# A change to a kernel

A Trainium2 kernel in Tile. Each change is traced through the code before it is run; then its result is given, and at the end why.

## The inputs

From the reference program:

~~~python
kernel_name = 'mk_conv_attn_hybrid_d2_conv_nhwc256_8cb289'
~~~

The reference program's inputs, by name, type and shape:

~~~text
x: float32 [8, 32, 32, 256]
L0_conv_conv_w: float32 [3, 3, 256, 192]
L0_conv_conv_b: float32 [192]
L0_conv_qkv_w: float32 [256, 192]
L0_conv_qkv_b: float32 [192]
L0_conv_attn_w: float32 [64, 64]
L0_conv_attn_b: float32 [64]
L0_conv_key_rel_w: float32 [63, 8]
L0_conv_key_rel_h: float32 [63, 8]
L1_attn_W_q: float32 [256, 128]
L1_attn_W_k: float32 [256, 128]
L1_attn_W_v: float32 [256, 128]
L1_attn_W_o: float32 [128, 256]
L1_attn_b_o: float32 [256]
L1_ffn_Wr: float32 [256, 8]
L1_ffn_br: float32 [8]
L1_ffn_W1: float32 [8, 256, 512]
L1_ffn_b1: float32 [8, 512]
L1_ffn_W2: float32 [8, 512, 256]
L1_ffn_b2: float32 [8, 256]
L1_ffn_gamma: float32 [256]
L1_ffn_beta: float32 [256]
~~~

## The kernel

This version passes the check below. Parts that the changes do not touch are left out, as marked.

~~~python
import math
from collections import deque
from contextlib import ExitStack
import concourse.bass as bass
import concourse.tile as tile
from concourse import mybir
from concourse._compat import with_exitstack
from concourse.masks import make_identity
FP = mybir.dt.float32
FR = mybir.dt.float32r
I32 = mybir.dt.int32
AF = mybir.ActivationFunctionType
ALU = mybir.AluOpType
AX = mybir.AxisListType
PSUM = bass.MemoryType.PSUM
P = 128
B, HH, WW, C = 8, 32, 32, 256
S = HH * WW
NT = S // P
KC = C // P
NH, DH, DK = 8, 8, 64
HG = 4
NG = NH // HG
CO = C - DK
U = 128
E, F = 8, 512
NF = F // P
TOPK = 2
IB = 256
R_M, R_Y = 32, 96
NIB = IB // P
GSIZE = 8
# ... lines 33 to 59 left out
):
# ... lines 61 to 63 left out
    const = ctx.enter_context(tc.tile_pool(name="const", bufs=1))
# ... lines 65 to 69 left out
    ident = const.tile([P, P], FP, tag="ident", name="ident")
# ... lines 71 to 82 left out
        nc.scalar.activation(y, y, AF.Exp, scale=-0.5)
# ... lines 84 to 87 left out
    def layer_stats(pool, st, mv, n, eps):
        for i in range(n):
            nc.vector.bn_aggr(mv[:, i, :], st[:, i : i + 1, :])
        rsqrt(pool, mv[:, 0:n, 1], eps)
    with ExitStack() as ph:
# ... lines 93 to 99 stand in the diff
        def load_image(b):
            t = work.tile([P, NT, C], FP, tag="T", name="T", bufs=2)
            for g in range(2):
                nc.sync.dma_start(
                    out=t[:, 4 * g : 4 * g + 4, :], in_=xt[b, g * 512 : g * 512 + 512].rearrange("(p k) c -> p k c", k=4)
                )
# ... lines 106 to 124 stand in the diff
        rawc = rawc.rearrange("p (a b n) -> p b a n", a=3, b=3)
        convw = wp.tile([P, 6, 3 * KC, CO], FP, tag="convw", name="convw")
        cw = convw.rearrange("p j (a k) o -> p j a (k o)", k=KC)
        nc.scalar.mul(cw[:, 0], rawc[:, 0], 0.25)
# ... lines 129 to 148 left out
        for kc in range(KC):
# ... lines 150 to 156 left out
        kqb = wp.tile([P, 1], FP, tag="kqb", name="kqb")
        nc.vector.tensor_copy(kqb, pkb[:, 0:1])
        kqs = wp.tile([P, 1], FP, tag="kqs", name="kqs")
# ... lines 160 to 168 left out
        wqkv1 = wp.tile([P, 3, KC, U], FP, tag="wqkv1", name="wqkv1")
# ... lines 170 to 177 left out
        gavg = wp.tile([P, P // GSIZE, GSIZE], FP, tag="gavg", name="gavg")
# ... lines 179 to 181 left out
        gavg = gavg.rearrange("p g d -> p (g d)")
# ... lines 183 to 188 left out
        rel = []
        M = 2 * HH - 1
        for n, table in (("h", key_rel_h), ("w", key_rel_w)):
# ... lines 192 to 198 left out
            tab = pt_tile(f"tab{n}")
            base, bd = tab[:, 0:M], tab[:, 512 : 512 + M * HG]
            nc.vector.tensor_copy(base, pt[:, 0:M])
            if n == "w":
# ... lines 203 to 205 left out
                base = steps
# ... lines 207 to 215 left out
        bhs, bws = rel
        KM = wp.tile([P, NH, S], FR, tag="KM", name="KM")
# ... lines 218 to 231 left out
        KMb = KM.bitcast(FP)
# ... lines 233 to 235 left out
        vkh = vk[:, :, 0 : NH * (DH + 1)].rearrange("p j (h d) -> p j h d", d=DH + 1)
        nc.gpsimd.memset(vkh[:, :, :, DH : DH + 1], 1.0)
        kds = [drw.tile([2, DK, S], FP, tag=f"kd{i}", name=f"kd{i}") for i in range(2)]
        fds = [[drw.tile([96 * HG, S], FP, tag=f"fd{i}{g}", name=f"fd{i}{g}") for g in range(NG)] for i in range(2)]
        fys = [[drw.tile([2, P, S], FP, tag=f"fy{i}{g}", name=f"fy{i}{g}") for g in range(NG)] for i in range(2)]
# ... lines 241 to 247 left out
        class Fill:
# ... lines 249 to 256 left out
            def send(self, us):
                self.step()
                self.left += us
                while self.dense and self.left > 0:
                    cost = next(self.dense[0], None)
                    if cost is None:
                        self.dense.popleft()
                    else:
                        self.left -= cost
                        self.owed -= cost
                self.left = min(self.left, 0.0)
            def add(self, work, cost):
                self.dense.append(work)
                self.owed += cost
            def finish(self):
                while self.chains or self.dense:
                    self.send(1e9)
# ... lines 274 to 302 stand in the diff
            nc.vector.tensor_tensor(dm, dm, var, ALU.add)
# ... lines 304 to 339 stand in the diff
            kd = kds[b % 2]
# ... lines 341 to 347 stand in the diff
                        pv[:, j, :],
                        lhsT=base[kc][:, j * P : (j + 1) * P],
                        rhs=qkvw[:, kc, 2 * DK : 3 * DK],
# ... lines 351 to 364 stand in the diff
                [base[kc].rearrange("p (y q k) -> p k y q", q=NQ, k=4)[:, r] for kc in range(KC)] for r in range(4)
            )
            def inner(j, kc, q=slice(0, NQ)):
                return V[j][:, kc, NQ : NQ + HH * NQ].rearrange("p (y q) -> p y q", q=NQ)[:, :, q]
            def dve(out, a, f, b, op=ALU.add):
                nc.vector.scalar_tensor_tensor(out, a, f, b, ALU.mult, op)
            def pool(out, a, b, op):
                nc.gpsimd.tensor_tensor(out, a, b, op)
# ... lines 373 to 402 stand in the diff
                for i in range(4):
                    nc.sync.dma_start(
                        out=qs.bitcast(FP)[32 * i : 32 * i + 32, g],
                        in_=kqb_[DK + 32 * g : DK + 32 * g + 32, i // 2, :],
                    )
            fd = fds[b % 2]
            for g in range(NG):
                for c in range(2):
                    nc.sync.dma_start(
                        out=fd[g].rearrange("(l c p) s -> c p l s", c=2, p=32)[c, :, 0:2],
                        in_=kqb_[DK + 32 * g : DK + 32 * g + 32],
                    )
            for g in range(NG):
                nc.gpsimd.tensor_copy(
# ... lines 417 to 437 stand in the diff
                        rhs=src[:, :, i * 32 : (i + 1) * 32],
# ... lines 439 to 471 stand in the diff
            for i, j in enumerate(pair):
                for dy in range(3):
                    for kc in range(KC):
# ... lines 475 to 487 left out
            else:
# ... lines 489 to 498 left out
                else:
                    for k in range(4):
                        nc.vector.scalar_tensor_tensor(
                            Tg[:, k], sd[k % 2], float(2**k), Tg[:, k], ALU.mult, ALU.add
                        )
            yield 0.36
        class Unit:
# ... lines 506 to 512 stand in the diff
                    nc.sync.dma_start(out=self.Fb[0 : R_M + 64, a], in_=fd[:, :, cols])
                for l in range(2):
                    r = R_Y + 16 * l
                    for a in range(2):
                        nc.sync.dma_start(
# ... lines 518 to 554 stand in the diff
                        out=self.Fb[R_M : R_M + 33 : 32, :, h],
                        in_=mb.bitcast(FP)[h : 2 * HG : HG].unsqueeze(1).to_broadcast([2, 2, 512]),
                    )
            def weigh(self, j, hl):
                if j not in self.pts:
                    self.pts[j] = pt_tile("PT").rearrange("p (h s) -> p h s", h=HG)
                st = st_tile("st")
                nc.tensor.matmul(
                    st,
                    lhsT=KM[:, self.g * HG + hl, j * P : (j + 1) * P],
                    rhs=self.F[:, j // 4, hl, :],
                    start=True,
# ... lines 567 to 573 stand in the diff
                for hl in range(HG):
                    nc.tensor.matmul(
                        self.po[32 * hl : 32 * hl + 32, :],
                        lhsT=vk[:, j, (self.g * HG + hl) * (DH + 1) : (self.g * HG + hl) * (DH + 1) + 32],
                        rhs=pt[:, hl, :],
                        start=j == 0,
                        stop=j == NT - 1,
                    )
                if j == NT - 1:
# ... lines 583 to 589 stand in the diff
                        self.os[:, i : 512 : 4],
                        ident,
                    )
                pav = pa.rearrange("p (i h c) -> p i h c", i=4, h=HG)
                rc = work.tile([P, 4, HG, 1], FP, tag="rc", name="rc")
                nc.vector.reciprocal(rc, pav[:, :, :, DH : DH + 1])
                nc.vector.tensor_tensor(
                    at[:, self.half * 4 : self.half * 4 + 4, self.g * 32 : self.g * 32 + 32].rearrange(
                        "p i (h d) -> p i h d", d=DH
                    ),
                    pav[:, :, :, 0:DH],
                    rc.to_broadcast([P, 4, HG, DH]),
                    ALU.mult,
# ... lines 603 to 661 stand in the diff
                        pv[:, j, :],
                        lhsT=sec.nT[:, kc, t * P : (t + 1) * P],
                        rhs=wqkv1[:, 2, kc, :],
                        start=kc == 0,
                        stop=kc == KC - 1,
                    )
# ... lines 668 to 756 stand in the diff
                    self.turn()
            def turn(self):
                blk, i, pr = self.scored.pop(0)
                for c in range(2):
                    tp = st_tile("tp").rearrange("p (j t) -> p j t", j=4)
# ... lines 762 to 764 left out
                    dst = blk.pt[:, c * 4 : c * 4 + 4, i * P : (i + 1) * P]
# ... lines 766 to 773 left out
            def drain(self, ahead):
                while self.scored:
                    self.turn()
                    ahead(2)
                while self.turned:
                    self.turned.pop(0).finish()
# ... lines 780 to 830 stand in the diff
                            pa[:, i, :], lhsT=os[:, i * P : (i + 1) * P], rhs=wo, start=True, stop=True
                        )
                    for i in range(NIB):
# ... lines 834 to 837 left out
                for i in range(NIB):
                    it = ib * NIB + i
                    att.scores(blk, i, sec.qk[:, 0, it * P : (it + 1) * P], sec.qk[:, 1], blk.rs, 1.0 / math.sqrt(U))
# ... lines 841 to 847 stand in the diff
            layer_stats(work, sums.pop(b), mv2[:, b], NT, 1e-5)
            shift = work.tile([P, 2, NT], FP, tag="shift", name="shift")
            nc.vector.tensor_tensor(shift[:, 0, :], mv2[:, b, :, 0], mv2[:, b, :, 1], ALU.mult)
# ... lines 851 to 863 stand in the diff
            yield None
# ... lines 865 to 871 stand in the diff
                )
            nc.vector.tensor_copy(meanT[:, :, b], pmt[:, 0:KC])
            del T[b]
            yield None
        with tc.manual_schedule():
            nc.scalar.preload_act_table_set(LNEXP)
# ... lines 878 to 898 stand in the diff
    fw = ctx.enter_context(tc.tile_pool(name="fw", bufs=2))
    work = ctx.enter_context(tc.tile_pool(name="fwork", bufs=2))
    ps_t = ctx.enter_context(tc.tile_pool(name="ps_t", bufs=2, space=PSUM))
# ... lines 902 to 922 left out
        return small.tile(shape, FP, tag=name, name=name)
    plog = ps_t.tile([P, 512], FP, tag="t", name="plog")
    for kc in range(KC):
# ... lines 926 to 933 left out
        nc.scalar.activation(dst, d, AF.Exp, accum_out=s)
# ... lines 935 to 1007 left out
    def load_image(b):
        t = work.tile([P, NT, C], FP, tag="T2", name="T2")
        nc.sync.dma_start(out=t, in_=Td[b])
        return t
# ... lines 1012 to 1027 left out
    nxt = load_experts(0)
    tn = load_image(0)
    for b in range(B):
        ws, Tb = nxt, tn
        if b + 1 < B:
            tn = load_image(b + 1)
            nxt = load_experts(b + 1)
# ... lines 1035 to 1040 left out
        for kc in range(KC):
            for q in range(2):
                tp = ps_t.tile([P, 4, P], FP, tag="t", name="tp2")
                for j in range(4):
                    nc.tensor.transpose(tp[:, j, :], n2[:, q * 4 + j, kc * P : (kc + 1) * P], ident)
                dst = n2T[:, kc, q * 512 : (q + 1) * 512]
                src = tp.rearrange("p j t -> p (j t)")
# ... lines 1048 to 1052 left out
        for q in range(2):
# ... lines 1054 to 1069 left out
            st = work.tile([P, 4, 6], FP, tag="fst", name="fst")
            mv = work.tile([P, 4, 2], FP, tag="fmv", name="fmv")
# ... lines 1072 to 1124 left out
def kernel(**inputs):
# ... lines 1126 to 1132 left out
    for name in _INS:
        a = _np.ascontiguousarray(inputs[name])
        arrays[f"in_{name}_dram"] = a
        args.append(nc.dram_tensor(f"in_{name}_dram", a.shape, _mybir.dt.from_np(a.dtype), kind="ExternalInput").ap())
    for i, (shape, dtype) in enumerate(_OUTS):
        dt = _mybir.dt.from_np(_np.dtype(dtype))
        args.append(nc.dram_tensor(f"out_{i}_dram", shape, dt, kind="ExternalOutput").ap())
# ... lines 1140 to 1143 left out
~~~

## The check

Each version is built for the chip and then run in the instruction-level simulator with its race detector on. The run must end, and the outputs must be finite and agree with the reference within bounds. A version can fail by a data race, a semaphore race, a deadlock, NaN or inf, wrong values, a read of memory that it has not written, or a refusal by the build. The simulator fills memory that was never written with NaN and refuses most reads of bytes that still belong to an earlier tile. Tile gives a tile its slot at its first write; tiles of one tag take their slots in the order in which the code first writes them, while other ready work may be reordered; a deadlock over slots is found when the kernel is built.

## Change 1, to the kernel above

~~~diff
--- before.py
+++ after.py
@@ -93,7 +93,7 @@
         wp = ph.enter_context(tc.tile_pool(name="wp", bufs=1))
         work = ph.enter_context(tc.tile_pool(name="work", bufs=1))
         drw = ph.enter_context(tc.tile_pool(name="drw", bufs=1, space=bass.MemoryType.DRAM))
-        ps_lg = ph.enter_context(tc.tile_pool(name="ps_lg", bufs=2, space=PSUM))
+        ps_lg = ph.enter_context(tc.tile_pool(name="ps_lg", bufs=4, space=PSUM))
         ps_st = ph.enter_context(tc.tile_pool(name="ps_st", bufs=2, space=PSUM))
         ps_mi = ph.enter_context(tc.tile_pool(name="ps_mi", bufs=1, space=PSUM))
         ps_po = ph.enter_context(tc.tile_pool(name="ps_po", bufs=1, space=PSUM))
@@ -106,19 +106,21 @@
             return t
         T = {0: load_image(0)}
         def lg_tile(name):
-            return ps_lg.tile([P, 2, 512], FP, tag="lg", name=name)
+            return ps_lg.tile([P, 512], FP, tag="lg", name=name)
         def st_tile(name):
             return ps_st.tile([P, 512], FP, tag="st", name=name)
         def mi_tile(name):
             return ps_mi.tile([P, 512], FP, tag="mi", name=name)
         def pt_tile(name, dt=FP):
             return work.tile([P, 2048], dt, tag="pt", name=name, bufs=3)
-        def f_tile(name, dt=FR):
-            return work.tile([P, 2, HG, 512], dt, tag="F", name=name, bufs=3)
+        def f_tile(name, place, dt=FR):
+            return work.tile([P, 2, HG, 512], dt, tag=f"F{place}", name=name)
+        def b_tile(name, dt=FP):
+            return work.tile([P, S], dt, tag="b", name=name, bufs=3)
         qkvw = wp.tile([P, KC, 3 * DK], FP, tag="qkvw", name="qkvw")
         raww = pt_tile("raww")[:, 0 : KC * 3 * DK].rearrange("p (k o) -> p k o", k=KC)
         nc.scalar.dma_start(out=raww, in_=qkv_w.rearrange("(k p) o -> p k o", p=P))
-        rawc = f_tile("rawc", FP).rearrange("p a h s -> p (a h s)")[:, 0 : 9 * KC * CO]
+        rawc = f_tile("rawc", 2, FP).rearrange("p a h s -> p (a h s)")[:, 0 : 9 * KC * CO]
         nc.scalar.dma_start(
             out=rawc.rearrange("p (m o) -> p m o", o=CO), in_=conv_w.rearrange("a b (k p) o -> p (a b k) o", p=P)
         )
@@ -274,29 +276,24 @@
         fill = Fill()
         ready = {}
         def normalise(b):
-            st = work.tile([P, KC, 2, 6], FP, tag="gst", name="gst")
-            mv = work.tile([P, KC, 2], FP, tag="gmv", name="gmv")
-            def turned(kc):
+            st = work.tile([P, KC, 2, 6], FP, tag="lst", name="gst")
+            mv = work.tile([P, KC, 2], FP, tag="lmv", name="gmv")
+            def turned(kc, g):
                 tp = lg_tile("tpx")
-                for j in range(NT):
-                    nc.tensor.transpose(
-                        tp[:, j // 4, j % 4 : 512 : 4],
-                        T[b][:, j, kc * P : (kc + 1) * P],
-                        ident,
-                    )
+                for k in range(4):
+                    nc.tensor.transpose(tp[:, k:512:4], T[b][:, 4 * g + k, kc * P : (kc + 1) * P], ident)
                 return tp
             for kc in range(KC):
-                tp = turned(kc)
-                for q in range(2):
-                    nc.vector.bn_stats(st[:, kc, q, :], tp[:, q, :])
+                for g in range(2):
+                    nc.vector.bn_stats(st[:, kc, g, :], turned(kc, g))
+                    yield None
                 nc.vector.bn_aggr(mv[:, kc, :], st[:, kc].rearrange("p q s -> p (q s)"))
-                yield None
             mean, var = mv[:, :, 0:1], mv[:, :, 1:2]
             yield None
             pm = lg_tile("pm")
-            nc.tensor.matmul(pm[:, 0, 0:KC], lhsT=gavg, rhs=mv[:, :, 0], start=True, stop=True)
+            nc.tensor.matmul(pm[:, 0:KC], lhsT=gavg, rhs=mv[:, :, 0], start=True, stop=True)
             gm = work.tile([P, KC, 1], FP, tag="gm", name="gm")
-            nc.vector.tensor_copy(gm[:, :, 0], pm[:, 0, 0:KC])
+            nc.vector.tensor_copy(gm[:, :, 0], pm[:, 0:KC])
             dm = work.tile([P, KC, 1], FP, tag="dm", name="dm")
             nc.vector.tensor_tensor(dm, mean, gm, ALU.subtract)
             nc.vector.tensor_tensor(dm, dm, dm, ALU.mult)
@@ -304,36 +301,40 @@
             yield None
             yield None
             pv = lg_tile("pv")
-            nc.tensor.matmul(pv[:, 0, 0:KC], lhsT=gavg, rhs=dm[:, :, 0], start=True, stop=True)
+            nc.tensor.matmul(pv[:, 0:KC], lhsT=gavg, rhs=dm[:, :, 0], start=True, stop=True)
             gr = work.tile([P, KC], FP, tag="gr", name="gr")
-            nc.vector.tensor_copy(gr, pv[:, 0, 0:KC])
+            nc.vector.tensor_copy(gr, pv[:, 0:KC])
             rsqrt(work, gr, 1e-5)
-            base = [
-                work.tile([P, S], FP, tag="v1", name="base"),
-                work.tile([P, S], FP, tag="pr", name="base", bufs=2),
-            ]
-            for kc in range(KC):
-                tp = turned(kc)
-                nc.vector.tensor_scalar(
-                    base[kc], tp.rearrange("p a s -> p (a s)"), gm[:, kc, :], gr[:, kc : kc + 1], ALU.subtract, ALU.mult
-                )
-                yield None
+            for _ in range(3):
+                yield None
+            base = [b_tile("base") for kc in range(KC)]
+            for g in range(2):
+                for kc in range(KC):
+                    nc.vector.tensor_scalar(
+                        base[kc][:, g * 512 : g * 512 + 512],
+                        turned(kc, g),
+                        gm[:, kc, :],
+                        gr[:, kc : kc + 1],
+                        ALU.subtract,
+                        ALU.mult,
+                    )
+                    yield None
             nc.gpsimd.tensor_tensor(T[b], T[b], l0b.to_broadcast([P, NT, C]), ALU.add)
-            kq = work.tile([P, S], FP, tag="pr", name="kq", bufs=2)
+            kq = b_tile("kq")
             kqh = work.tile([P, 2, S], FR, tag="kqh", name="kqh")
             kqb_ = kqh.bitcast(FP)
-            pk = lg_tile("pk")
             for q in range(2):
+                pk = lg_tile("pk")
                 for kc in range(KC):
                     nc.tensor.matmul(
-                        pk[:, q, :],
+                        pk,
                         lhsT=qkvw[:, kc, 0 : 2 * DK],
                         rhs=base[kc][:, 512 * q : 512 * (q + 1)],
                         start=kc == 0,
                         stop=kc == KC - 1,
                     )
                 c = slice(q * 512, (q + 1) * 512)
-                nc.vector.tensor_scalar(kq[:, c], pk[:, q, :], kqb, kqs, ALU.add, ALU.mult)
+                nc.vector.tensor_scalar(kq[:, c], pk, kqb, kqs, ALU.add, ALU.mult)
                 nc.scalar.copy(kqh[:, 0, c], kq[:, c])
                 nc.gpsimd.tensor_tensor(kqh[:, 1, c], kq[:, c], kqh[:, 0, c], ALU.subtract)
                 yield None
@@ -341,7 +342,10 @@
             nc.sync.dma_start(out=kd.rearrange("l p s -> p l s"), in_=kqb_[0:DK])
             ready[b] = kqb_
             yield None
-            pv = lg_tile("pvv")[:, 0].rearrange("p (j c) -> p j c", c=DK)
+            while b > 0 and (done[b - 1] < NT or not may_query.get(b)):
+                yield None
+            qs, qx = queries(b)
+            pv = mi_tile("pvv").rearrange("p (j c) -> p j c", c=DK)
             for j in range(NT):
                 for kc in range(KC):
                     nc.tensor.matmul(
@@ -351,14 +355,19 @@
                         start=kc == 0,
                         stop=kc == KC - 1,
                     )
-                if j == 3:
+                if j % 2:
                     yield None
             v0[b] = work.tile([P, NT, DK], FP, tag="v0", name="v0")
             nc.vector.tensor_tensor(v0[b], pv, vb.unsqueeze(1).to_broadcast([P, NT, DK]), ALU.add)
             yield None
-            while b > 0 and done[b - 1] < NT:
-                yield None
             yield from combine(b, base)
+            yield from features(b, qs, qx)
+            yield None
+            yield None
+            yield None
+            units[b, 0] = Unit(b, 0)
+            yield None
+        may_query, units = {}, {}
         v0 = {}
         def combine(b, base):
             d0, d1, d2, d3 = (
@@ -373,30 +382,30 @@
             for kc in range(KC):
                 dve(inner(5, kc), d1[kc], -4.0, d3[kc])
                 dve(inner(0, kc), d0[kc], -4.0, d2[kc])
-            for kc in range(KC):
                 pool(inner(1, kc), inner(5, kc), inner(0, kc), ALU.add)
                 pool(inner(2, kc), inner(5, kc), inner(0, kc), ALU.subtract)
-            for kc in range(KC):
                 pool(inner(0, kc), d3[kc], d1[kc], ALU.subtract)
                 pool(inner(5, kc), d2[kc], d0[kc], ALU.subtract)
+                yield None
             done[b] = 0
             fill.add(convolve_pair(b, 0, (1, 2)), 12 * 0.36)
             yield None
+            yield None
             h, t = slice(1, NQ), slice(0, NQ - 1)
             for kc in range(KC):
-                yield None
                 dve(inner(3, kc), inner(5, kc), 2.0, inner(0, kc))
                 dve(inner(4, kc), inner(5, kc), -2.0, inner(0, kc))
+                yield None
                 dve(inner(5, kc), inner(5, kc), -4.0, d2[kc], ALU.subtract)
                 dve(inner(0, kc), d1[kc], -4.0, inner(0, kc))
                 dve(inner(0, kc, h), d3[kc][:, :, t], 4.0, inner(0, kc, h))
                 pool(inner(5, kc, t), inner(5, kc, t), d0[kc][:, :, h], ALU.add)
+                yield None
             for g, pair in ((0, (3, 4)), (0, (0, 5)), (1, (1, 2)), (1, (3, 4)), (1, (0, 5))):
                 fill.add(convolve_pair(b, g, pair), 12 * 0.36)
-            yield None
         def queries(b):
             kqb_ = ready.pop(b)
-            scr = f_tile("scr").rearrange("p w h s -> p (w h s)")
+            scr = f_tile("scr", b % 2).rearrange("p w h s -> p (w h s)")
             qs = scr[:, 0 : 2 * S].rearrange("p (g s) -> p g s", g=NG)
             qx = scr[:, 2 * S : 4 * S].rearrange("p (g s) -> p g s", g=NG)
             for g in range(NG):
@@ -417,21 +426,18 @@
                     qx[:, g].rearrange("p (x y) -> p y x", y=HH), qs[:, g].rearrange("p (y x) -> p y x", x=WW)
                 )
             return qs, qx
-        def keys(b):
+        def keys(b, g):
+            hs = slice(g * HG, (g + 1) * HG)
             for i in range(4):
                 nc.sync.dma_start(
-                    out=KMb[8 * i : 8 * i + 8], in_=kds[b % 2][i % 2].rearrange("(d h) s -> d h s", h=NH)
+                    out=KMb[8 * i : 8 * i + 8, hs],
+                    in_=kds[b % 2][i % 2].rearrange("(d h) s -> d h s", h=NH)[:, hs],
                 )
         def features(b, qs, qx):
-            turned = [
-                work.tile([P, 2, S], FR, tag="kqh", name="rel"),
-                pt_tile("rel", FR).rearrange("p (l s) -> p l s", l=2),
-            ]
-            for which, half in ((1, 0), (1, 1), (0, 0), (0, 1)):
-                pr = lg_tile("prel").rearrange("p a (i g s) -> p (a i) g s", g=NG, s=32)
-                tab, src = ((bhs, qs), (bws, qx))[which]
-                for n in range(16):
-                    i = half * 16 + n
+            def piece(tab, src, q):
+                pr = lg_tile("prel").rearrange("p (i g s) -> p i g s", g=NG, s=32)
+                for n in range(8):
+                    i = q * 8 + n
                     nc.tensor.matmul(
                         pr[:, n],
                         lhsT=tab[:, (WW - 1 - i) * HG : (2 * WW - 1 - i) * HG],
@@ -439,33 +445,39 @@
                         start=True,
                         stop=True,
                     )
-                    if n == 7:
-                        yield None
-                if which == 0:
-                    rows = pt_tile("rel", FR).rearrange("p (g l s) -> p g l s", g=NG, l=2)
+                return pr
+            for q in range(4):
+                pr = piece(bhs, qs, q).rearrange("p i g s -> p g i s")
+                r = b_tile("rel", FR).rearrange("p (l g s) -> p l g s", l=2, g=NG)
+                hi, lo = (r[:, l].rearrange("p g (i s) -> p g i s", s=32) for l in range(2))
+                nc.scalar.copy(hi, pr)
+                nc.vector.tensor_tensor(lo, pr, hi, ALU.subtract)
                 for g in range(NG):
-                    if which == 0:
-                        ps = pr[:, :, g, :]
-                        hi, lo = (rows[:, g, l].rearrange("p (y x) -> p y x", x=WW) for l in range(2))
-                    else:
-                        ps = pr[:, :, g, :].rearrange("p x y -> p y x")
-                        hi, lo = (
-                            turned[g][:, l].rearrange("p (y x) -> p y x", x=WW)[:, :, half * 16 : half * 16 + 16]
-                            for l in range(2)
-                        )
+                    nc.sync.dma_start(
+                        out=fys[b % 2][g][:, :, q * 256 : q * 256 + 256].rearrange("l p s -> p l s"),
+                        in_=r.bitcast(FP)[:, :, g],
+                    )
+                yield None
+            whole = work.tile([P, 2, S], FR, tag="kqh", name="rel")
+            turned = [[whole[:, l] for l in range(2)], [b_tile("rel", FR) for l in range(2)]]
+            for q in range(4):
+                pr = piece(bws, qx, q)
+                for g in range(NG):
+                    ps = pr[:, :, g].rearrange("p x y -> p y x")
+                    hi, lo = (t.rearrange("p (y x) -> p y x", x=WW)[:, :, q * 8 : q * 8 + 8] for t in turned[g])
                     nc.scalar.copy(hi, ps)
                     nc.vector.tensor_tensor(lo, ps, hi, ALU.subtract)
-                    if which == 0:
-                        nc.sync.dma_start(
-                            out=fys[b % 2][g][:, :, half * 512 : half * 512 + 512].rearrange("l p s -> p l s"),
-                            in_=rows.bitcast(FP)[:, g],
-                        )
-                    elif half == 1:
-                        tb = turned[g].bitcast(FP)
-                        dst = fds[b % 2][g][R_M * HG : (R_M + 64) * HG].rearrange("(l p) s -> p l s", p=P)
-                        for p in (slice(HG, 64), slice(64, P)):
-                            nc.sync.dma_start(out=dst[p], in_=tb[p])
-                yield None
+                if q < 3:
+                    yield None
+            for g in range(NG):
+                dst = fds[b % 2][g][R_M * HG : (R_M + 64) * HG].rearrange("(l p) s -> p l s", p=P)
+                for p in (slice(HG, 64), slice(64, P)):
+                    if g == 0:
+                        nc.sync.dma_start(out=dst[p], in_=whole.bitcast(FP)[p])
+                    else:
+                        for l in range(2):
+                            nc.sync.dma_start(out=dst[p, l], in_=turned[g][l].bitcast(FP)[p])
+            yield None
         done = {}
         def convolve_pair(b, g, pair):
             pc = mi_tile("pc")[:, 0 : 2 * CO].rearrange("p (j o) -> p j o", j=2)
@@ -506,7 +518,7 @@
             def __init__(self, b, n):
                 self.half, self.g = divmod(n, NG)
                 g, cols = self.g, slice(self.half * 512, self.half * 512 + 512)
-                self.F = f_tile("F")
+                self.F = f_tile("F", 2 if n == 3 else (b + n) % 2)
                 self.Fb = self.F.bitcast(FP)
                 fd = fds[b % 2][g].rearrange("(r h) s -> r h s", h=HG)
                 for a in range(2):
@@ -518,37 +530,40 @@
                             out=self.Fb[r : r + 16, a],
                             in_=fys[b % 2][g][l, 64 * a : 64 * a + 64, cols].rearrange("(i h) s -> i h s", h=HG),
                         )
-                self.mx = work.tile([P, 4, HG], FP, tag="mx", name="mx", bufs=2)
-                self.scored = 0
+                self.mx = work.tile([P, 2, 4, HG], FP, tag="mx", name="mx", bufs=2)
+                self.scored = self.gathered = 0
                 self.pts = {}
                 self.po = None
             def score(self):
-                i, hl = divmod(self.scored, HG)
+                n, a = divmod(self.scored, 2)
+                i, hl = divmod(n, HG)
                 self.scored += 1
                 lg = lg_tile("lg")
-                for a in range(2):
-                    nc.tensor.matmul(
-                        lg[:, a, :],
-                        lhsT=self.F[:, a, hl, i * P : (i + 1) * P],
-                        rhs=KM[:, self.g * HG + hl, a * 512 : (a + 1) * 512],
-                        start=True,
-                        stop=True,
-                    )
-                nc.vector.tensor_reduce(
-                    self.mx[:, i, hl : hl + 1], lg.rearrange("p a s -> p (a s)"), AX.X, ALU.max, negate=True
+                nc.tensor.matmul(
+                    lg,
+                    lhsT=self.F[:, a, hl, i * P : (i + 1) * P],
+                    rhs=KM[:, self.g * HG + hl, a * 512 : (a + 1) * 512],
+                    start=True,
+                    stop=True,
                 )
+                nc.vector.tensor_reduce(self.mx[:, a, i, hl : hl + 1], lg, AX.X, ALU.max, negate=True)
             def fold(self):
+                assert self.scored == 32
+                m = self.mx[:, 0]
+                nc.vector.tensor_tensor(m, m, self.mx[:, 1], ALU.min)
                 mh = work.tile([P, 4, 2, HG], FR, tag="mh", name="mh", bufs=2)
-                nc.vector.tensor_copy(mh[:, :, 0, :], self.mx)
-                nc.vector.tensor_tensor(mh[:, :, 1, :], self.mx, mh[:, :, 0, :], ALU.subtract)
-                pm = lg_tile("pmx")[:, 0, :]
+                nc.vector.tensor_copy(mh[:, :, 0, :], m)
+                nc.vector.tensor_tensor(mh[:, :, 1, :], m, mh[:, :, 0, :], ALU.subtract)
+                self.mh = mh
+            def fold_in(self):
+                pm = lg_tile("pmx")
                 for i in range(4):
                     nc.tensor.transpose(
                         pm[0:8, i * P : (i + 1) * P],
-                        mh.bitcast(FP)[:, i].rearrange("p l h -> p (l h)"),
+                        self.mh.bitcast(FP)[:, i].rearrange("p l h -> p (l h)"),
                         ident,
                     )
-                mb = work.tile([8, 512], FR, tag="aT", name="mb")
+                mb = work.tile([8, 512], FR, tag="os", name="mb")
                 nc.vector.tensor_copy(mb, pm[0:8])
                 for h in range(HG):
                     nc.sync.dma_start(
@@ -567,7 +582,8 @@
                     stop=True,
                 )
                 nc.scalar.activation(self.pts[j][:, hl, :], st, AF.Exp)
-            def gather(self, j):
+            def gather(self):
+                j, self.gathered = self.gathered, self.gathered + 1
                 if self.po is None:
                     self.po = ps_po.tile([P, 512], FP, tag="po", name="po")
                 pt = self.pts.pop(j)
@@ -583,7 +599,7 @@
                     self.os = work.tile([P, 512], FP, tag="os", name="os")
                     nc.scalar.copy(self.os, self.po)
             def settle(self, at):
-                pa = lg_tile("pa")[:, 0, :]
+                pa = lg_tile("pa")
                 for i in range(4):
                     nc.tensor.transpose(
                         pa[:, i * P : (i + 1) * P],
@@ -603,59 +619,64 @@
                 )
         class Second:
             def __init__(self, b):
-                big = f_tile("nqk", FP).rearrange("p w h s -> p (w h s)")
+                big = f_tile("nqk", 2, FP).rearrange("p w h s -> p (w h s)")
                 self.nT = big[:, 0 : 2 * S].rearrange("p (k s) -> p k s", k=KC)
                 self.qk = big[:, 2 * S : 4 * S].rearrange("p (i s) -> p i s", i=2)
-                self.v = work.tile([P, NT, U], FP, tag="v1", name="v1")
-        def project(b, at, sec, half, gaps):
+                self.v = b_tile("v1").rearrange("p (t u) -> p t u", u=U)
+        def project(b, sec, half, gaps):
             ts = range(half * 4, half * 4 + 4)
             cols = slice(half * 512, (half + 1) * 512)
+            at = ats[b]
             tp = lg_tile("tpa")
             for j, t in enumerate(ts):
-                nc.tensor.transpose(tp[0:DK, 0, j * P : (j + 1) * P], at[:, t, :], ident)
+                nc.tensor.transpose(tp[0:DK, j * P : (j + 1) * P], at[:, t, :], ident)
             aT = work.tile([DK, 512], FP, tag="aT", name="aT")
-            nc.vector.tensor_copy(aT, tp[0:DK, 0, :])
+            nc.vector.tensor_copy(aT, tp[0:DK])
             for _ in range(gaps[0]):
                 yield None
-            assert done[b] >= half * 4 + 4
-            pp = lg_tile("pp")[:, 0, 0 : 4 * DK].rearrange("p (t c) -> p t c", c=DK)
+            assert done[b] == NT
+            pp = lg_tile("pp")[:, 0 : 4 * DK].rearrange("p (t c) -> p t c", c=DK)
             for j in range(4):
                 nc.tensor.matmul(pp[:, j, :], lhsT=aT[:, j * P : (j + 1) * P], rhs=aw, start=True, stop=True)
             Th = T[b][:, half * 4 : half * 4 + 4]
             nc.vector.tensor_tensor(Th[:, :, CO:C], pp, Th[:, :, CO:C], ALU.add)
             st = work.tile([P, 4, 6], FP, tag="lst", name="lst")
             mv = work.tile([P, 4, 2], FP, tag="lmv", name="lmv")
+            yield None
             for j in range(4):
                 nc.vector.bn_stats(st[:, j, :], Th[:, j, :])
+                if j % 2:
+                    yield None
             layer_stats(work, st, mv, 4, 1e-5)
             for _ in range(gaps[1]):
                 yield None
-            tps = lg_tile("tpn")
+            tps = [lg_tile("tpn") for kc in range(KC)]
             for j in range(4):
                 n = work.tile([P, 2 * CO], FP, tag="n", name="n", bufs=2)[:, 0:C]
                 nc.vector.tensor_scalar(n, Th[:, j, :], mv[:, j, 0:1], mv[:, j, 1:2], ALU.subtract, ALU.mult)
                 for kc in range(KC):
-                    nc.tensor.transpose(tps[:, kc, j * P : (j + 1) * P], n[:, kc * P : (kc + 1) * P], ident)
+                    nc.tensor.transpose(tps[kc][:, j * P : (j + 1) * P], n[:, kc * P : (kc + 1) * P], ident)
                 nc.gpsimd.tensor_tensor(Th[:, j, :], Th[:, j, :], n, ALU.add)
             for kc in range(KC):
                 if kc == 0:
-                    nc.vector.tensor_copy(sec.nT[:, kc, cols], tps[:, kc, :])
+                    nc.vector.tensor_copy(sec.nT[:, kc, cols], tps[kc])
                 else:
-                    nc.scalar.copy(sec.nT[:, kc, cols], tps[:, kc, :])
+                    nc.scalar.copy(sec.nT[:, kc, cols], tps[kc])
             nc.gpsimd.tensor_tensor(Th, Th, bo.to_broadcast([P, 4, C]), ALU.add)
             for _ in range(gaps[2]):
                 yield None
-            pq = lg_tile("pq")
             for i in range(2):
+                pq = lg_tile("pq")
                 for kc in range(KC):
                     nc.tensor.matmul(
-                        pq[:, i, :], lhsT=wqkv1[:, i, kc, :], rhs=sec.nT[:, kc, cols], start=kc == 0, stop=kc == KC - 1
+                        pq, lhsT=wqkv1[:, i, kc, :], rhs=sec.nT[:, kc, cols], start=kc == 0, stop=kc == KC - 1
                     )
                 if i == 0:
-                    nc.vector.tensor_copy(sec.qk[:, i, cols], pq[:, i, :])
+                    nc.vector.tensor_copy(sec.qk[:, i, cols], pq)
                 else:
-                    nc.scalar.copy(sec.qk[:, i, cols], pq[:, i, :])
-            pv = lg_tile("pv1")[:, 0, :].rearrange("p (j u) -> p j u", u=U)
+                    nc.scalar.copy(sec.qk[:, i, cols], pq)
+                yield None
+            pv = lg_tile("pv1").rearrange("p (j u) -> p j u", u=U)
             for j, t in enumerate(ts):
                 for kc in range(KC):
                     nc.tensor.matmul(
@@ -668,89 +689,106 @@
             nc.scalar.copy(sec.v[:, half * 4 : half * 4 + 4, :], pv)
             yield None
         NU = 2 * NG
-        LAG = 2
-        def first_layer(b, units):
-            at = work.tile([P, NT, DK], FP, tag="at", name="at")
-            if b > 0:
-                fill.chains.append(token_mean(b - 1))
-            sec = None
+        def take_values(b):
+            nc.gpsimd.tensor_copy(vkh[:, :, :, 0:DH], v0.pop(b).rearrange("p j (h d) -> p j h d", d=DH))
+        def fetch(b):
+            T[b] = load_image(b)
+            for _ in range(4):
+                yield None
+        def pace(b, s, p):
+            if done.get(b, NT) < NT:
+                left, later = 4 * (15 - s) - p, 5.0 if s < NT else 0.0
+            else:
+                left, later = 4 * (32 - s + 15) - p, 5.0
+            return max(fill.owed - later, 0.0) / max(left, 1)
+        ats = {}
+        def settle(b, n):
+            if n == 0:
+                ats[b] = work.tile([P, NT, DK], FP, tag="at", name="at")
+            units[b, n].settle(ats[b])
+        def first_layer(b):
             more = b + 1 < B
-            lead = NT + LAG
-            for s in range(units[0].scored // 2, NU * NT + lead + 1):
-                u, j = divmod(s, NT)
-                w, k = divmod(s - lead, NT)
-                g, l = divmod(s - lead - 1, NT)
-                score, weigh = u < NU, 0 <= w < NU
-                if s % NT == 0 and 0 < u <= NU:
-                    units[u - 1].fold()
-                    if u < NU - 1:
-                        units.append(Unit(b, u + 1))
-                if s == 12 and more:
-                    T[b + 1] = load_image(b + 1)
-                    fill.chains.append(normalise(b + 1))
-                if s == 3 * NT + 4:
-                    sec = Second(b)
-                    fill.chains.append(project(b, at, sec, 0, (2, 4, 2)))
-                if s == 4 * NT + 3 and more:
-                    while b + 1 not in ready:
+            for s in range(NU * NT):
+                n, j = divmod(s, NT)
+                unit = units[b, n]
+                nxt = (b, n + 1) if n + 1 < NU else (b + 1, 0) if more else None
+                if s == 0:
+                    if b > 0:
+                        keys(b, 1)
+                elif s == NT:
+                    units[b, 2] = Unit(b, 2)
+                    if b > 0:
+                        while fill.chains:
+                            fill.send(0.4)
+                        second_layer(b - 1, sec, [units[b, 0].gather, lambda: settle(b, 0)], units[b, 2])
+                        fill.chains.append(token_mean(b - 1))
+                    else:
+                        units[b, 0].gather()
                         fill.send(0.4)
-                    qs = queries(b + 1)
-                us = 0.13
-                if done[b] < NT:
-                    us = fill.owed / (2 * max(17 - s, 1))
-                if score:
-                    units[u].score()
-                if weigh:
-                    units[w].weigh(k, 0)
-                if not score:
-                    fill.send(0.2)
-                if score:
-                    units[u].score()
-                if weigh:
-                    units[w].weigh(k, 1)
-                if score:
-                    fill.send(us)
-                if 0 <= g < NU:
-                    units[g].gather(l)
-                if weigh:
-                    units[w].weigh(k, 2)
-                if g > 0 and l == 0:
-                    units[g - 1].settle(at)
-                fill.send(us if score else 0.2)
-                if weigh:
-                    units[w].weigh(k, 3)
-            while fill.chains:
-                fill.send(0.4)
-            assert done[b] == NT
-            rel = None
-            if more:
-                keys(b + 1)
-                rel = features(b + 1, *qs)
-            fill.send(0.7)
-            if more:
-                next(rel)
-            units[NU - 1].settle(at)
-            fill.send(0.7)
-            for c in project(b, at, sec, 1, (1, 6, 1)):
-                if c is None:
-                    fill.send(0.6)
-            if more:
-                next(rel)
-            return sec, rel
+                        settle(b, 0)
+                    if more:
+                        fill.chains.append(fetch(b + 1))
+                        fill.chains.append(normalise(b + 1))
+                elif s == NT + 1:
+                    units[b, 3] = Unit(b, 3)
+                elif s == 2 * NT:
+                    may_query[b + 1] = True
+                elif s == 3 * NT and more:
+                    keys(b + 1, 0)
+                    units[b + 1, 1] = Unit(b + 1, 1)
+                for p in range(HG):
+                    place = 4 * j + p
+                    unit.weigh(j, p)
+                    if nxt in units:
+                        u = units[nxt]
+                        while u.scored < min(32, (place - 3) * 4 // 3 + 1):
+                            u.score()
+                        if place == 28:
+                            u.fold()
+                        elif place == 30:
+                            u.fold_in()
+                    elif nxt is not None:
+                        assert place < 28
+                    if p == 1:
+                        if j > 0:
+                            unit.gather()
+                        elif n > 1:
+                            units[b, n - 1].gather()
+                        elif s == 0 and b > 0:
+                            units[b - 1, NU - 1].gather()
+                    if place == 3:
+                        if n > 1:
+                            settle(b, n - 1)
+                        elif n == 0 and b > 0:
+                            settle(b - 1, NU - 1)
+                    if s == 0 and p == 2:
+                        take_values(b)
+                    if s == 1 and p == 0 and b > 0:
+                        sec = Second(b - 1)
+                        for half in range(2):
+                            fill.chains.append(project(b - 1, sec, half, (2, 4, 2)))
+                    fill.send(pace(b, s, p) * (0.6 if p == 1 else 1.13))
         class Attention:
             def __init__(self):
                 self.scored, self.turned = [], []
                 self.beside = lambda: None
             def scores(self, blk, i, q, k, rs, scale):
-                lg = lg_tile("lg1")
+                lg = [lg_tile("lg1") for h in range(2)]
+                nm = work.tile([P, 3], FP, tag="nm", name="nm", bufs=4)
                 for h in range(2):
-                    nc.tensor.matmul(lg[:, h, :], lhsT=q, rhs=k[:, h * 512 : (h + 1) * 512], start=True, stop=True)
-                lg = lg.rearrange("p h k -> p (h k)")
-                nm = work.tile([P, 1], FP, tag="nm", name="nm", bufs=4)
-                nc.vector.tensor_reduce(nm, lg, AX.X, ALU.max, negate=True)
-                nc.vector.tensor_scalar(nm, nm, scale, None, ALU.mult)
-                pr = work.tile([P, S], FP, tag="pr", name="pr", bufs=2)
-                nc.scalar.activation(pr, lg, AF.Exp, bias=nm, scale=scale, accum_out=rs[:, i : i + 1])
+                    nc.tensor.matmul(lg[h], lhsT=q, rhs=k[:, h * 512 : (h + 1) * 512], start=True, stop=True)
+                    nc.vector.tensor_reduce(nm[:, h : h + 1], lg[h], AX.X, ALU.max, negate=True)
+                nc.vector.tensor_scalar(nm[:, 2:3], nm[:, 0:1], nm[:, 1:2], scale, ALU.min, ALU.mult)
+                pr = b_tile("pr")
+                for h in range(2):
+                    nc.scalar.activation(
+                        pr[:, h * 512 : (h + 1) * 512],
+                        lg[h],
+                        AF.Exp,
+                        bias=nm[:, 2:3],
+                        scale=scale,
+                        accum_out=rs[:, h, i : i + 1],
+                    )
                 self.scored.append((blk, i, pr))
                 self.beside()
                 if len(self.scored) > 1:
@@ -780,51 +818,35 @@
         class Block:
             def __init__(self, finish):
                 self.pt = pt_tile("pt").rearrange("p (j q) -> p j q", j=NT)
-                self.rs = work.tile([P, NIB], FP, tag="rs", name="rs", bufs=4)
+                self.rs = work.tile([P, 2, NIB], FP, tag="rs", name="rs", bufs=4)
                 self._finish = finish
             def finish(self):
                 rc = work.tile([P, NIB], FP, tag="rc1", name="rc1", bufs=2)
-                nc.vector.reciprocal(rc, self.rs)
+                nc.vector.tensor_tensor(rc, self.rs[:, 0], self.rs[:, 1], ALU.add)
+                nc.vector.reciprocal(rc, rc)
                 self._finish(self.pt, rc)
         att = Attention()
-        def take_values(b):
-            nc.gpsimd.tensor_copy(
-                vkh[:, :, :, 0:DH], v0.pop(b).rearrange("p j (h d) -> p j h d", d=DH)
-            )
-        def second_layer(b, sec, rel):
-            more = b + 1 < B
+        def second_layer(b, sec, before, unit):
             st2 = work.tile([P, NT, 6], FP, tag="lst2", name="lst2")
-            units = []
-            if more:
-                take_values(b + 1)
-            pieces = [2]
             def beside():
-                if more and pieces[0] < 8:
-                    next(rel)
-                    pieces[0] += 1
-                    if pieces[0] in (6, 8):
-                        units.append(Unit(b + 1, pieces[0] // 2 - 3))
-                    fill.send(0.35)
-                else:
-                    ahead(2)
+                if before:
+                    before.pop(0)()
+                fill.send(0.35)
             def ahead(n):
-                for _ in range(n if units else 0):
-                    units[0].score()
+                for _ in range(n if unit else 0):
+                    unit.score()
                 fill.send(0.35)
             att.beside = beside
             for ib in range(S // IB):
                 def finish(pt, rc, ib=ib):
-                    po = ps_po.tile([P, 512], FP, tag="po", name="po1")
+                    po = lg_tile("po1")
                     for jc in range(NT):
                         nc.tensor.matmul(
                             po[:, 0:IB], lhsT=sec.v[:, jc, :], rhs=pt[:, jc, :], start=jc == 0, stop=jc == NT - 1
                         )
                     os = work.tile([P, 512], FP, tag="os", name="os1")[:, 0:IB]
                     nc.scalar.copy(os, po[:, 0:IB])
-                    if ib >= 2:
-                        ahead(2)
-                    else:
-                        fill.send(0.5)
+                    ahead(2 if ib >= 2 else 0)
                     pa = st_tile("pa1").rearrange("p (i c) -> p i c", c=C)
                     for i in range(NIB):
                         nc.tensor.matmul(
@@ -841,7 +863,6 @@
             ahead(2)
             att.drain(ahead)
             sums[b] = st2
-            return units
         sums = {}
         def token_mean(b):
             nc.sync.dma_start(out=Td[b], in_=T[b])
@@ -851,13 +872,11 @@
             nc.vector.tensor_reduce(shift[:, 1, 0:1], shift[:, 0, :], AX.X, ALU.add)
             for _ in range(3):
                 yield None
-            pm = lg_tile("pmean")[:, 0, :]
+            pm = lg_tile("pmean")
             for t in range(NT):
                 nc.tensor.matmul(
                     pm[0:1, 0:C], lhsT=mv2[:, b, t, 1:2], rhs=T[b][:, t, :], start=t == 0, stop=t == NT - 1
                 )
-                if t == 3:
-                    yield None
             nc.tensor.matmul(pm[0:1, C : C + 1], lhsT=shift[:, 1, 0:1], rhs=inv_s, start=True, stop=True)
             off = work.tile([1, 1], FP, tag="off", name="off")
             nc.scalar.copy(off, pm[0:1, C : C + 1])
@@ -865,7 +884,7 @@
             mrow = work.tile([1, 2 * CO], FP, tag="n", name="mrow", bufs=2)[:, 0:C]
             nc.vector.tensor_scalar(mrow, pm[0:1, 0:C], 1.0 / S, off, ALU.mult, ALU.subtract)
             yield None
-            pmt = lg_tile("pmt")[:, 0, :]
+            pmt = lg_tile("pmt")
             for kc in range(KC):
                 nc.tensor.matmul(
                     pmt[:, kc : kc + 1], lhsT=mrow[:, kc * P : (kc + 1) * P], rhs=one, start=True, stop=True
@@ -878,21 +897,26 @@
             fill.chains.append(normalise(0))
             while fill.chains:
                 fill.send(1.0)
-            rel = features(0, *queries(0))
-            keys(0)
-            while 0 not in v0:
+            units[0, 1] = Unit(0, 1)
+            for g in range(NG):
+                keys(0, g)
+            for _ in range(32):
+                units[0, 0].score()
+                fill.send(0.2)
+            units[0, 0].fold()
+            fill.send(0.4)
+            units[0, 0].fold_in()
+            fill.send(2.0)
+            for b in range(B):
+                first_layer(b)
+            units[B - 1, NU - 1].gather()
+            settle(B - 1, NU - 1)
+            sec = Second(B - 1)
+            for half in range(2):
+                fill.chains.append(project(B - 1, sec, half, (1, 3, 1)))
+            while fill.chains:
                 fill.send(1.0)
-            take_values(0)
-            units = []
-            for i in range(8):
-                fill.send(1.5)
-                next(rel)
-            for g in range(NG):
-                units.append(Unit(0, g))
-            fill.send(5.0)
-            for b in range(B):
-                sec, rel = first_layer(b, units)
-                units = second_layer(b, sec, rel)
+            second_layer(B - 1, sec, [], None)
             fill.chains.append(token_mean(B - 1))
             fill.finish()
     small = ctx.enter_context(tc.tile_pool(name="small", bufs=1))
~~~

### Trace

1. The hunks in order.
   - `ps_lg`: 2 to 4 bufs.
   - `lg_tile` is halved to `[P, 512]`; tag `F` becomes `F0..F2`; new tag `b` (3 bufs) replaces `v1` and `pr`; `rawc` moves to F2.
   - `normalise`: per-half transposes, `lst`/`lmv` tags, `pvv` on `mi`, a `may_query` gate, and `combine`, `features` and `Unit(b, 0)` inside the chain.
   - `combine`: kc loops merged. `queries`: scr in `F{b%2}`. `keys`: per head group. `features`: quarter pieces.
   - `Unit`: F placement, `mx` split by half, `fold`/`fold_in`, `mb` on tag `os`.
   - `Second`, `project`, `first_layer`, `scores`, `Block`, `second_layer`: second layer delayed one image; `po1` moves to `lg`.
   - `token_mean` and the driver follow.

2. PSUM. One `[P, 512]` fp32 tile is 2 KiB, one bank. The total is 4 + 2 + 1 + 1 = 8 banks, exactly the Trainium skill's eight. Every matmul output stays inside one bank. SBUF: tag `b` is 3 × 4 KiB, replacing 4 + 2 × 4; the F tags keep 3 × 16 KiB. Growth is `mx` and a few small columns, offset by the dropped `gst` and `gmv`. It closes.

3. Does `features` index correctly? `"p (i g s)"` with g=2, s=32 gives i=8; four pieces cover 32. `r` viewed as `l=2, g=2` leaves s=256, matching `q * 256 : q * 256 + 256`. `dst[p]` is `[60, 2, S]` or `[64, 2, S]` against `whole`; `dst[p, l]` is `[.., S]` against a turned tile. Shapes agree. `hi` is a ScalarE copy from PSUM and `lo` has one PSUM input, both legal.

4. Tag `b`, three slots. `normalise` writes base0, base1, kq. kq's readers end before `kd`. The four `rel` tiles rotate through free slots, each released by its DMAs; base's last readers are in `combine`, which precedes `features`. Then two turned tiles. In the second layer, v1 holds one slot and `pr` uses two: with one pair pending, a second `pr` is written, then `if len(self.scored) > 1` turns the oldest. Are the two phases ever interleaved? `normalise(b + 1)` is appended after `second_layer(b - 1, ...)` returns, and `project` starts at s=1 of the next image. `Unit(b+1, 0)` is the chain's last real act, so the next check matters.

5. Chain pacing. `Fill.step` is left out; `project` twice in `fill.chains` with one-slot `aT` implies one chain at a time, which is not visible. On that reading, from s=8 there are 32 sends to s=16: token_mean about 6 or 7, fetch 4 or 5, normalise to its gate 17 (4+1+2+3+4+2+1). That is about 30, inside 32. At s=16 `may_query[b + 1] = True` precedes the sends. Then pvv takes 4 resumptions, v0 1, combine 8 yields (2+2+4), features 8, three yields, and `Unit` comes at resumption 25, with 32 sends before s=24. So `Unit(b + 1, 1)` at s=24 reads `fds` and `fys` already written, and `assert place < 28` is not reached without a unit. A few sends of slack remain.

6. The gate also needs `done[b-1] == NT`. `pace` spreads owed work over `4 * (15 - s) - p`; at s=15 the divisor is 1, so everything owed is sent, with factor 1.13. That precedes s=16. Can `pvv`, held in the single `mi` slot over four yields, meet a `pc` tile? The gate requires the prior convolution done, and this image's pairs are added only in `combine`, after v0 reads `pvv`. No cycle appears.

7. F places. Unit(b,0) and Unit(b,2) use b%2, Unit(b,1) uses the other, Unit(b,3) uses 2. Unit(b,2) is created at s=8, after unit 0's last weigh. scr for b+1 takes (b+1)%2 at s≥16, after unit 1. Unit(b+1,0) follows scr's last reader. Unit(b+1,1) takes b%2 at s=24, after unit 2. `Second(b-1)` takes place 2 after unit (b-1,3) has finished, and Unit(b,3) at s=9 comes after the second layer drains. All releases stand earlier in the code.

8. Keys and values. `keys(b+1, 0)` at s=24 replaces heads 0..3; unit 3 uses heads 4..7. `keys(b, 1)` at s=0 replaces heads 4..7 after unit (b-1,3)'s last weigh and before Unit(b,1) scores at place 3. `take_values(b)` at s=0, p=2 follows the last gather of (b-1,3) at p=1; the first gather of (b,0) is at s=1.

9. Scoring counts. The limit is `(place - 3) * 4 // 3 + 1`: place 3 gives 1, place 15 gives 17, place 27 gives 33, clipped to 32. `fold` at 28 satisfies `assert self.scored == 32`. In the second layer, visible `ahead(2)` calls number a handful, far under 32. With negated maxima, `ALU.min` of the halves is the negative of the overall maximum, right in both `fold` and `scores`. `rs` halves are summed before the reciprocal.

10. `os` and `po`. Gather 7 writes os at place 1, settle reads it at place 3, and `mb` comes at place 30. For unit 0 the first `beside` gathers and the second settles, before any `finish` writes `os1`. Accumulation in `po` runs over j=0..7, released by the copy before the next unit's gather 0. `po1` no longer contends there.

11. lg lifetime over yields. `tps` and `lg1` pairs are written and read without a yield. Only `pm` in `token_mean` crosses one yield, from `off` to `mrow`; at about places 3 to 6 of n=1 the gap holds one or two score tiles, fewer than the three other slots.

12. T lifetime, two slots. `T[b-1]` is read until `token_mean(b-1)`; `fetch(b+1)` is queued behind it. With serial chains the load is written after the last reader. `ats[b]` is first written after both projections of b-1, because `while fill.chains: fill.send(0.4)` flushes them before `second_layer`.

13. `combine` with merged kc: `inner(1)` and `inner(2)` read the old 5 and 0 before they are overwritten for the same kc. V1 and V2 are not touched in the second half, so the early pair (1, 2) reads stable data.

14. Weighing. No fault is found. The riskiest new access is the read of `fds`/`fys` by `Unit(b + 1, 1)` at s=24, resting on the count in step 5 and `may_query[b + 1] = True` at s=16. What remains is the unseen `step` and the tight one-slot tags, where a deadlock would be the likeliest failure. The forecast is a pass.

Verdict before the run: it passes the check (chance of passing: 77 in 100).

### Result

The version passed the check.

## Why change 1 passed

A near version deadlocked:

~~~text
DeadlockException: Deadlock detected!
Tile os1_2706 (needed by I-2707, InstTensorCopy from kernel.py::847) is waiting for a slot of tag 'os' of pool 'work' (bufs=1); all of that tag's slots are held by os_2611.
If the tiles on a line above must be live at the same time, raise bufs= for their tag or give some of them another tag.
  line 1163, in kernel: with _tile.TileContext(nc) as tc:
~~~

From that version to this one:

~~~diff
--- before.py
+++ after.py
@@ -721,8 +721,10 @@
                         while fill.chains:
                             fill.send(0.4)
-                        second_layer(b - 1, sec, units[b, 0].gather, units[b, 2])
+                        second_layer(b - 1, sec, [units[b, 0].gather, lambda: settle(b, 0)], units[b, 2])
                         fill.chains.append(token_mean(b - 1))
                     else:
                         units[b, 0].gather()
+                        fill.send(0.4)
+                        settle(b, 0)
                     if more:
                         fill.chains.append(fetch(b + 1))
@@ -756,7 +758,7 @@
                             units[b - 1, NU - 1].gather()
                     if place == 3:
-                        if n > 0:
+                        if n > 1:
                             settle(b, n - 1)
-                        elif b > 0:
+                        elif n == 0 and b > 0:
                             settle(b - 1, NU - 1)
                     if s == 0 and p == 2:
@@ -827,8 +829,7 @@
         def second_layer(b, sec, before, unit):
             st2 = work.tile([P, NT, 6], FP, tag="lst2", name="lst2")
-            hooks = [before]
             def beside():
-                if hooks:
-                    hooks.pop()()
+                if before:
+                    before.pop(0)()
                 fill.send(0.35)
             def ahead(n):
@@ -916,5 +917,5 @@
             while fill.chains:
                 fill.send(1.0)
-            second_layer(B - 1, sec, lambda: None, None)
+            second_layer(B - 1, sec, [], None)
             fill.chains.append(token_mean(B - 1))
             fill.finish()
~~~

Tag `os` has one slot, shared by three tiles: `os` in `gather`, `os1` in `finish` and `mb` in `fold_in`. The change runs image b-1's second layer at s == NT of image b, before unit (b, 0) has made its last gather. That gather writes `os`, whose readers are the transposes in `settle`.

The line that holds is `second_layer(b - 1, sec, [units[b, 0].gather, lambda: settle(b, 0)], units[b, 2])`. `beside` runs `before.pop(0)()` inside each `scores`, so the first call gathers and the second settles. `self.beside()` stands before `if len(self.scored) > 1:`, and a block needs two turns, so no `finish` writes `os1` earlier.

The near version passed only `units[b, 0].gather` and left `settle` to `if n > 0:` at place 3, after the whole second layer. `os1` then had to take the slot while `os` still waited for a reader written later. The message says so: `os1_2706` waits for tag 'os' (bufs=1), held by `os_2611`. Only `gather` names a tile `os`; the image is likely b = 1, the first to run this call.

On a chip. No chip run of this version is shown, and a pass in the simulator leaves that open.

The trace in hindsight. The forecast was right, and step 10 decided it: "the first `beside` gathers and the second settles, before any `finish` writes os1".

Step 11 is false in "the gap holds one or two score tiles". Before `token_mean` the second layer has scored `units[b, 2]` at least 6 times: two `finish` calls with `ib >= 2` and the closing `ahead(2)`. The limit at place 6 is 5, so the gap holds none.

Step 2's "offset by the dropped `gst` and `gmv`" holds once tiles are padded to 32 bytes per partition: `mx` grows by 128 bytes, `nm` and `rs` by none, and the dropped tags free 96 + 32 = 128. Unpadded, the growth is 192 bytes against 112.

The counts 17, 25 and 32 in steps 5 and 9 recount correctly. Step 5 rested on the left-out `step`, step 9's "handful" on left-out lines. The pass settles both, and the slot-deadlock doubt of step 14, for the simulator.

To carry over. When a change moves a phase between a one-slot tile's write and its reader, list every tile of that tag in code order and check that the last reader is written before the next tile's first write, callbacks included.
